# A change to a kernel

A Trainium2 kernel in Tile. Each change is traced through the code before it is run; then its result is given, and at the end why.

## The inputs

From the reference program:

~~~python
kernel_name = 'mk_hybrid_d2_jaxref_r8_1fa5bc'
~~~

The reference program's inputs, by name, type and shape:

~~~text
L0_attn_a_x: float32 [32, 256, 128]
L0_attn_a_ln_gamma: float32 [128]
L0_attn_a_ln_beta: float32 [128]
L0_attn_a_in_w_f: float32 [512, 128]
L0_attn_a_conv_w_f: float32 [256, 1, 4]
L0_attn_a_conv_b_f: float32 [256]
L0_attn_a_xp_w_f: float32 [40, 256]
L0_attn_a_dtp_w_f: float32 [256, 8]
L0_attn_a_dtp_b_f: float32 [256]
L0_attn_a_A_log_f: float32 [256, 16]
L0_attn_a_D_f: float32 [256]
L0_attn_a_out_w_f: float32 [128, 256]
L0_attn_a_in_w_b: float32 [512, 128]
L0_attn_a_conv_w_b: float32 [256, 1, 4]
L0_attn_a_conv_b_b: float32 [256]
L0_attn_a_xp_w_b: float32 [40, 256]
L0_attn_a_dtp_w_b: float32 [256, 8]
L0_attn_a_dtp_b_b: float32 [256]
L0_attn_a_A_log_b: float32 [256, 16]
L0_attn_a_D_b: float32 [256]
L0_attn_a_out_w_b: float32 [128, 256]
L0_attn_a_proj_w: float32 [128, 256]
L0_attn_a_proj_b: float32 [128]
L0_attn_b_A: float32 [128, 128]
L0_attn_b_B: float32 [128, 128]
L0_attn_b_C: float32 [128, 128]
L0_attn_b_gamma: float32 [128]
L0_attn_b_beta: float32 [128]
L0_ffn_dw_kernel: float32 [128, 1, 3]
L0_ffn_dw_bias: float32 [128]
L0_ffn_pw_w: float32 [128, 128]
L0_ffn_pw_b: float32 [128]
L0_ffn_router_w: float32 [8, 128]
L0_ffn_router_b: float32 [8]
L0_ffn_expert_w: float32 [8, 128, 128]
L0_ffn_expert_b: float32 [8, 128]
L0_ffn_out_w: float32 [128, 128]
L0_ffn_out_b: float32 [128]
L0_ffn_norm_w: float32 [128]
L0_ffn_ff_down_w: float32 [32, 128]
L0_ffn_ff_down_b: float32 [32]
L0_ffn_ff_up_w: float32 [128, 32]
L0_ffn_ff_up_b: float32 [128]
L1_attn_a_qkv_w: float32 [128, 384]
L1_attn_a_qkv_b: float32 [384]
L1_attn_a_rq_w: float32 [128, 32]
L1_attn_a_rq_b: float32 [32]
L1_attn_a_rkv_w: float32 [128, 64]
L1_attn_a_rkv_b: float32 [64]
L1_attn_a_rout_w: float32 [32, 128]
L1_attn_a_rout_b: float32 [128]
L1_attn_a_out_w: float32 [128, 128]
L1_attn_a_out_b: float32 [128]
L1_attn_a_gl_w: float32 [8, 1]
L1_attn_a_gr_w: float32 [8, 1]
L1_attn_b_Wq: float32 [128, 128]
L1_attn_b_Wk: float32 [128, 128]
L1_attn_b_Wv: float32 [128, 128]
L1_attn_b_Wo: float32 [128, 128]
L1_ffn_ln_gamma: float32 [128]
L1_ffn_ln_beta: float32 [128]
L1_ffn_router_w: float32 [128, 8]
L1_ffn_gate_up_w: float32 [8, 128, 1024]
L1_ffn_down_w: float32 [8, 512, 128]
L1_ffn_shared_gate_up_w: float32 [128, 256]
L1_ffn_shared_down_w: float32 [128, 128]
~~~

## The kernel

This version passes the check below. Parts that the changes do not touch are left out, as marked.

~~~python
from contextlib import ExitStack, nullcontext
from typing import Any, NamedTuple
import ml_dtypes
import numpy as np
import concourse.bacc as bacc
import concourse.bass as bass
import concourse.tile as tile
from concourse import mybir
from concourse._compat import with_exitstack
from concourse.bass_utils import run_bass_kernel_spmd
F32 = mybir.dt.float32
BF16 = mybir.dt.bfloat16
I32 = mybir.dt.int32
U32 = mybir.dt.uint32
AF = mybir.ActivationFunctionType
ALU = mybir.AluOpType
AX = mybir.AxisListType
PSUM = bass.MemoryType.PSUM
P = 128
B, L = 32, 256
NT = B * L
CH = 512
NCH = NT // CH
DI, DS, DTR, DCONV = 256, 16, 8, 4
E = 8
H, HD = 16, 8
LH, NLAT = 4, 64
FF = 512
ROWS = NT
BLK = 256
NBLK = 2 * NT // BLK + E - 1
FILL = 30 * 3 * P
SPARE = -(-(E * ROWS + (E - 1) * BLK) // FILL) * FILL
RW = P + 2
NEG = -1.0e30
SCALE = float(1.0 / np.sqrt(HD))
# ... lines 37 to 42 left out
    def __init__(self):
        self.parts, self.at, self.n = [], {}, 0
    def add(self, name, a):
        a = np.asarray(a)
        a = a.reshape(a.shape[0], -1)
        self.parts.append(a)
        self.at[name] = (self.n, a.shape[0], a.shape[1])
        self.n += a.shape[1]
    def array(self, rows):
        out = np.zeros((rows, self.n), np.float32)
        for (start, r, w), a in zip(self.at.values(), self.parts):
            out[:r, start : start + w] = a
        return out
    def view(self, t, name):
        start, r, w = self.at[name]
        return t[0:r, start : start + w]
def halves(v):
    v = np.asarray(v)
    return np.moveaxis(v.reshape(2, P, *v.shape[1:]), 0, 1)
def col(v):
    return np.asarray(v).reshape(-1, 1)
def spaced(w, x):
    w = np.asarray(w)
    out = np.zeros((w.shape[0], 8, 16), np.float32)
    out[:, :, :HD] = w.reshape(w.shape[0], 2, 8, HD)[:, x]
    return out.reshape(w.shape[0], P)
def pack_inputs(i):
    mam, com, att, row, taps = (Packed() for _ in range(5))
    turn = np.arange(DI).reshape(2, 32, 4).transpose(0, 2, 1).reshape(DI)
# ... lines 72 to 155 left out
def shape_constants():
# ... lines 157 to 163 left out
    c1.add("rev", np.tile(np.arange(E, 0, -1, dtype=np.float32), (P, 4)))
# ... lines 165 to 177 left out
    c1.add("region", np.tile(np.arange(E, dtype=np.float32) * ROWS, (P, 1)))
# ... lines 179 to 192 left out
    half = HD // 2
    inv = np.float32(10000.0) ** (-np.arange(half, dtype=np.float32) * np.float32(2.0) / np.float32(HD))
    ang = (np.arange(L, dtype=np.float32)[:, None] * inv[None]).astype(np.float32)
    at = (feat % HD) // 2
# ... lines 197 to 205 left out
    def add_mask(allowed, reps):
        return np.tile(np.where(allowed, 0.0, NEG), (1, reps))
    q1 = q + P
    first = (k < q)[:, :P]
# ... lines 210 to 224 left out
def hybrid_kernel(ctx: ExitStack, tc, x_d, out_d, d, packs):
    nc = tc.nc
    mam, com, att, row, tap, cst, cst1 = (packs[k] for k in ("mam", "com", "att", "row", "tap", "cst", "cst1"))
    keep = ctx.enter_context(tc.tile_pool(name="keep", bufs=1))
    xs = [keep.tile([P, CH], F32, name=f"x{c}") for c in range(NCH)]
    cst_t = keep.tile([P, cst.n], F32, name="cst_t")
    row_t = keep.tile([P, row.n], F32, name="row_t")
    nc.sync.dma_start(cst_t, d["cst"])
    for c in range(NCH):
        nc.sync.dma_start(xs[c], x_d[:, c * CH : (c + 1) * CH])
    nc.scalar.dma_start(row_t, d["row"].partition_broadcast(P))
    late_t = {}
    def K(name):
        return cst.view(cst_t, name) if name in cst.at else cst1.view(late_t["cst1"], name)
    def W(name):
        return com.view(late_t["com"], name) if name in com.at else att.view(late_t["att"], name)
    def R(name):
        s, _, w = row.at[name]
        return row_t[:, s : s + w]
    ident = K("ident")
    def two(ap):
        return ap.rearrange("p (b t) -> p b t", b=2)
    def spread(pool, ps, sq, eps):
        vps = ps.tile([P, CH], F32, tag="m", name="vps")
        for t in range(4):
            nc.tensor.matmul(vps[:, t : t + 1], sq[:, t * P : (t + 1) * P], K("mean"), start=True, stop=True)
        var = pool.tile([P, 4], F32, tag="ln_var", name="var")
        nc.vector.tensor_scalar_add(var, vps[:, 0:4], eps)
        rstd = pool.tile([P, 4], F32, tag="ln_rstd", name="rstd")
# ... lines 254 to 256 left out
        rb = ps.tile([P, CH], F32, tag="m", name="rb")
        for t in range(4):
            nc.tensor.transpose(rb[:, t * P : (t + 1) * P], rstd[:, t : t + 1].to_broadcast([P, P]), ident)
        return rb
    def norm(pool, ps, src, bufs):
        cps = ps.tile([P, CH], F32, tag="m", name="cps")
        nc.tensor.matmul(cps, K("center"), src, start=True, stop=True)
        sq = pool.tile([P, CH], F32, tag="ln_sq", name="sq", bufs=bufs)
        nc.scalar.activation(sq, cps, AF.Square)
        xc = pool.tile([P, CH], F32, tag="ln_xc", name="xc", bufs=bufs)
        nc.scalar.copy(xc, cps)
        yield
        rb = yield from spread(pool, ps, sq, 1e-5)
        return xc, rb
    def pipeline(make, every, count=NCH, beside=None, newest=False):
        active, c, n = [], 0, 0
        while c < count or active:
            if c < count and n % every == 0:
                active.append(make(c))
                c += 1
            n += 1
            for g in active[::-1] if newest else list(active):
                if next(g, "end") == "end":
                    active.remove(g)
                if beside:
                    beside()
    with ExitStack() as ph:
        wp = ph.enter_context(tc.tile_pool(name="mw", bufs=1))
        mam_t = wp.tile([P, mam.n], F32, name="mam_t")
        nc.scalar.dma_start(mam_t, d["mam"])
        def M(name):
            return mam.view(mam_t, name)
        wconv, wout, A, skip = {}, {}, {}, {}
        with tc.tile_pool(name="mtap", bufs=1) as tp, tc.tile_pool(name="mprep", bufs=2, space=PSUM) as pp:
            tap_t = tp.tile([P, tap.n], F32, name="tap_t")
            nc.scalar.dma_start(tap_t, d["tap"].partition_broadcast(P))
            for k, s in enumerate("fb"):
                wconv[s] = wp.tile([P, DCONV, DI], F32, name="wconv" + s)
# ... lines 295 to 298 left out
                ea = tp.tile([P, 32], F32, name="ea" + s)
                nc.scalar.activation(ea, M("A_log" + s), AF.Exp)
                A[s] = wp.tile([P, 32], F32, name="A" + s)
                nc.vector.tensor_scalar_mul(A[s], ea, -1.0)
                wout[s] = wp.tile([P, 2, P], F32, name="wout" + s)
                skip[s] = wp.tile([P, 2, P], F32, name="skip" + s)
                pw = M("proj").rearrange("p (h o) -> p h o", h=2)[:, k, :]
                for h in range(2):
                    wps = pp.tile([P, CH], F32, tag="w", name="wps")
                    nc.tensor.matmul(wps[:, 0:P], M("out" + s)[:, h * P : (h + 1) * P], pw, start=True, stop=True)
                    nc.vector.tensor_copy(wout[s][:, h, :], wps[:, 0:P])
                    nc.vector.tensor_scalar_mul(skip[s][:, h, :], M("turn"), M("D" + s)[:, h : h + 1])
        PAD = DCONV - 1
        NX = DTR + 2 * DS + 1
        p2 = ph.enter_context(tc.tile_pool(name="m2", bufs=2))
        ps = ph.enter_context(tc.tile_pool(name="mps", bufs=2, space=PSUM))
        dram = ph.enter_context(tc.tile_pool(name="mdram", bufs=2, space=bass.MemoryType.DRAM))
        xpad = [wp.tile([P, 2, L + 2 * PAD], F32, name=f"xpad{k}") for k in range(2)]
# ... lines 317 to 319 left out
        ones = wp.tile([1, CH], F32, name="ones")
        nc.gpsimd.memset(ones, 1.0)
        outs, turn, scan = {}, [0], [None]
        def behind_scans():
            return tc.issue_after(scan[0].ins) if scan[0] else nullcontext()
        dAs = [ps.tile([P, 2, CH], F32, name=f"dA{k}", bufs=1) for k in range(2)]
        nought = wp.tile([P, 4, 1], F32, name="nought")
        nc.gpsimd.memset(nought, 0.0)
        def firsts(dA):
            return dA.rearrange("p k (b t) -> p (k b) t", b=2)[:, :, 0:1]
        nc.vector.memset(firsts(dAs[1]), 0.0)
        def rows_of(ap, at, dims, n_rows):
            return bass.AP(ap.tensor, ap.offset + at * CH, [[a * CH, n] for a, n in dims] + [[1, n_rows * CH]])
        def unit(k):
            c, s = k // 2, "fb"[k % 2]
            x, xnp = xs[c], xpad[c % 2]
            def pair():
                return ps.tile([P, 2, CH], F32, tag="m", name="m", bufs=1)
            def both(tag, bufs):
                return p2.tile([P, 2, CH], F32, tag=tag, name=tag, bufs=bufs)
            if s == "f":
                m = pair()
                nc.tensor.matmul(m[:, 0, :], K("center"), x, start=True, stop=True)
                sq = p2.tile([P, CH], F32, tag="ln_sq", name="sq", bufs=1)
                nc.scalar.activation(sq, m[:, 0, :], AF.Square)
                xc = p2.tile([P, CH], F32, tag="ln_xc", name="xc", bufs=1)
# ... lines 346 to 351 left out
                var = p2.tile([P, 8], F32, tag="ln_var", name="var")
                with behind_scans():
                    nc.vector.tensor_scalar_add(var[:, 0:4], vps[:, 0:4], 1e-5)
                    nc.vector.tensor_scalar(var[:, 4:8], vps[:, 0:4], 1.0 + 1e-5, 1e-10, ALU.mult, ALU.add)
                rstd = p2.tile([P, 8], F32, tag="ln_rstd", name="rstd")
                nc.gpsimd.tensor_tensor(rstd, var, K("mhalf"), ALU.pow)
# ... lines 358 to 360 left out
                for n in range(2):
                    for t in range(4):
                        nc.tensor.transpose(
                            m[:, n, t * P : (t + 1) * P],
                            rstd[:, 4 * n + t : 4 * n + t + 1].to_broadcast([P, P]),
                            ident,
                        )
                yield
                xin = p2.tile([P, CH], F32, tag="xin", name="xin", bufs=1)
# ... lines 370 to 372 left out
                xg = p2.tile([P, CH], F32, tag="ln_sq", name="xg", bufs=1)
                nc.vector.scalar_tensor_tensor(xg, xc, M("g"), m[:, 1, :], ALU.mult, ALU.mult)
                nc.scalar.activation(xnp[:, :, PAD : PAD + L], two(xg), AF.Identity, bias=M("b"))
                yield
            else:
                for _ in range(5):
                    yield
            m = pair()
            for h in range(2):
                for j in range(DCONV):
                    at = j if s == "f" else 2 * PAD - j
                    nc.tensor.matmul(
                        m[:, h, :],
                        wconv[s][:, j, h * P : (h + 1) * P],
                        xnp[:, :, at : at + L],
                        start=(j == 0),
                        stop=False,
                    )
                nc.tensor.matmul(
                    m[:, h, :], M("conv_b" + s)[:, h * P : (h + 1) * P], ones, start=False, stop=True
                )
                yield
# ... lines 395 to 399 left out
            for h in range(2):
                nc.tensor.matmul(m[0:NX, 0, :], xp[:, h, :], act[:, h, :], start=(h == 0), stop=(h == 1))
            xdbl = p2.tile([NX, CH], F32, tag="xdbl", name="xdbl")
            nc.scalar.activation(xdbl, m[0:NX, 0, :], AF.Identity, bias=M("one_row"))
            xdbl_d = dram.tile([2 * DS, CH], F32, tag="xdbl_d", name="xdbl_d")
            nc.sync.dma_start(xdbl_d, xdbl[DTR : DTR + 2 * DS, :])
            yield
            delta, du = both("delta", 1), both("du", 1)
            m = pair()
            for h in range(2):
                nc.tensor.matmul(m[:, h, :], M("dtp" + s)[:, h * P : (h + 1) * P], xdbl, start=True, stop=True)
            nc.scalar.activation(du, m, AF.Relu)
            nc.scalar.activation(delta, m, AF.Abs)
# ... lines 413 to 428 left out
            for n, t in (("delta", delta), ("du", du)):
                wide_d[n] = dram.tile([DI, CH], F32, tag=n + "_d", name=n + "_d")
# ... lines 431 to 442 left out
            nc.scalar.activation(gate, m, AF.Silu)
            bc = {}
            for n, at in (("B", 0), ("C", DS)):
                bc[n] = p2.tile([P, 4, CH], F32, tag="bc" + n, name="bc" + n)
                nc.sync.dma_start(
                    bc[n].rearrange("p g t -> p (g t)"), rows_of(xdbl_d, at, ((0, 32), (4, 4)), 4)
                )
            for _ in range(4):
                yield
            def load(h):
                out = []
                for n in ("delta", "du"):
                    t = p2.tile([P, 4, CH], F32, tag="wide" + n, name="wide" + n)
                    nc.sync.dma_start(
                        t.rearrange("p k t -> p (k t)"), rows_of(wide_d[n], h * P, ((4, 32), (0, 4)), 4)
                    )
                    out.append(t)
                return out
            wide = [load(0)]
            for _ in range(6):
                yield
            due, yps = [], {}
            def sum_up(i, prods):
                h, first = i // 8, i % 8 == 0
                if first:
                    yps[h] = ps.tile([P, CH], F32, tag="y", name="yps")
                    nc.tensor.matmul(
                        yps[h], skip[s][:, h, :], act[:, h, :], start=True, stop=False, skip_group_check=True
                    )
                for k in range(2):
                    at = 64 * (i % 2) + 32 * k
                    nc.tensor.matmul(
                        yps[h][at : at + 32, :],
                        K("states"),
                        prods[:, k, :],
                        start=False,
                        stop=(i % 8 > 5),
                        skip_group_check=True,
                        tile_position=(0, at),
                    )
            def gated(h):
                yg = p2.tile([P, CH], F32, tag=f"yg{s}{h}", name="yg", bufs=1)
                with behind_scans():
                    nc.vector.tensor_mul(yg, yps[h], gate[:, h, :])
                outs[s, h] = yg
            for i in range(19):
                if i < 16:
                    h, g, half = i // 8, i // 2 % 4, i % 2
                    if i == 2:
                        wide.append(load(1))
                    dw, duw = wide[h]
                    dA = dAs[i % 2]
                    if i % 4 != 1:
                        nc.scalar.copy(firsts(dA), nought)
                    for k in range(2):
                        at = 2 * i + k
                        steps = dw[:, 2 * half + k, :]
                        a = dA[:, k, :] if s == "f" else dA[:, 1 - k, :]
                        steps = steps if s == "f" else steps[:, ::-1]
                        nc.scalar.activation(
                            two(a)[:, :, 1:L], two(steps)[:, :, 1:L], AF.Exp, scale=A[s][:, at : at + 1]
                        )
                    dBu = p2.tile([P, 2, CH], F32, tag="dBu", name="dBu", bufs=4)
                    nc.gpsimd.tensor_mul(
                        dBu, duw[:, 2 * half : 2 * half + 2, :], bc["B"][:, g, :].unsqueeze(1).to_broadcast([P, 2, CH])
                    )
                    weights = bc["C"][:, g, :].unsqueeze(1).to_broadcast([P, 2, CH])
                    hs = dBu if i % 4 == 3 else dA
                    def flat(t, back=s == "b"):
                        t = t.rearrange("p k t -> p (k t)")
                        return t[:, ::-1] if back else t
                    out = flat(hs) if i % 4 == 3 else flat(hs, False)
                    scan[0] = nc.vector.tensor_tensor_scan(out, flat(dA, False), flat(dBu), 0.0, ALU.mult, ALU.add)
                    if i % 4 == 3:
                        prods = dBu
                        due.append((i + 1, lambda t=dBu, w=weights: nc.gpsimd.tensor_mul(t, t, w)))
                    else:
                        states = dA if s == "f" else dA[:, ::-1, ::-1]
                        prods = p2.tile([P, 2, CH], F32, tag="prod", name="pr", bufs=3)
                        nc.vector.tensor_mul(prods, states, weights)
                    due.append((i + 2, lambda i=i, t=prods: sum_up(i, t)))
                    if i % 8 == 7:
# ... lines 525 to 535 left out
        pipeline(unit, 16, 2 * NCH)
    late = ctx.enter_context(tc.tile_pool(name="late", bufs=1))
    routes = ctx.enter_context(tc.tile_pool(name="routes", bufs=1))
    rows_pool = ctx.enter_context(tc.tile_pool(name="rows", bufs=1, space=bass.MemoryType.DRAM))
    rows_in = [rows_pool.tile([SPARE, RW], F32, name=f"rows_in{n}") for n in range(2)]
    rows_out = rows_pool.tile([1 + 2 * NT + NBLK * BLK, P], F32, name="rows_out")
    late_t["cst1"] = late.tile([P, cst1.n], F32, name="cst1_t")
    late_t["att"] = late.tile([P, att.n], F32, name="att_t")
    mask_t = late.tile([P, d["masks"].shape[1]], BF16, name="mask_t")
# ... lines 545 to 548 left out
    ep = early.enter_context(tc.tile_pool(name="early", bufs=1))
    late_t["com"] = ep.tile([P, com.n], F32, name="com_t")
    nc.scalar.dma_start(late_t["com"], d["com"])
    n = SPARE // 30
    zero = ep.tile([P, n // P // 3 * RW], F32, name="zero")
    nc.gpsimd.memset(zero, 0.0)
    unfilled = [r[k * n : (k + 1) * n, :] for r in rows_in for k in range(30)]
    def fill(count):
        for part in unfilled[:count]:
            nc.sync.dma_start(
                part.rearrange("(p j r) f -> p j (r f)", p=P, j=3),
                zero.unsqueeze(1).to_broadcast([P, 3, n // P // 3 * RW]),
            )
        del unfilled[:count]
    identb = mask_t[:, 0:P]
    pwf = late.tile([P, 3, P], F32, name="pwf")
    pwb = late.tile([P, 1], F32, name="pwb")
    rqbs = late.tile([32, 1], F32, name="rqbs")
    with tc.tile_pool(name="prep", bufs=1, space=PSUM) as pp:
        for j in range(3):
            nc.vector.tensor_scalar_mul(pwf[:, j, :], W("pw"), W("dw")[:, j : j + 1])
        bps = pp.tile([P, CH], F32, name="bps")
        nc.tensor.matmul(bps[:, 0:1], W("pw"), W("dw_b"), start=True, stop=True)
        nc.vector.tensor_add(pwb, bps[:, 0:1], W("pw_b"))
    nc.vector.tensor_scalar_mul(rqbs, W("rq_b"), SCALE)
    def l0_ffn(c, pool, ps, pads):
        x, xp = xs[c], pads[c % len(pads)]
        def tile(tag, bufs=3, rows=P):
            return pool.tile([rows, CH], F32, tag=tag, name=tag, bufs=bufs)
        def new(tag, shape=(P, 4, E)):
            return pool.tile(list(shape), F32, tag="rt_" + tag, name="rt_" + tag)
        def wide(ap):
            return ap.unsqueeze(2).to_broadcast([P, 4, E])
        def bank(tag="m"):
            return ps.tile([P, CH], F32, tag=tag, name=tag)
# ... lines 584 to 601 left out
        nc.vector.tensor_add(
            lg,
            lps[:, 0 : 4 * E].rearrange("p (t e) -> p t e", t=4),
            R("rt0_b").unsqueeze(1).to_broadcast([P, 4, E]),
        )
        def best(v, tag):
            top = new("top" + tag, (P, 4))
            nc.vector.tensor_reduce(top, v, AX.X, ALU.max)
            eq = new("eq" + tag)
            nc.vector.tensor_tensor(eq, v, wide(top), ALU.is_equal)
            nc.vector.tensor_mul(eq, eq, rev)
            first = new("first" + tag, (P, 4))
            nc.vector.tensor_reduce(first, eq, AX.X, ALU.max)
            one = new("one" + tag)
            nc.vector.tensor_tensor(one, eq, wide(first), ALU.is_equal)
            return top, one
        top1, one1 = best(lg, "1")
        yield
        rest = new("rest")
        nc.vector.scalar_tensor_tensor(rest, one1, -3.0e38, lg, ALU.mult, ALU.add)
        top2, one2 = best(rest, "2")
        gap = new("gap", (P, 4))
# ... lines 624 to 627 left out
        w1, w2 = new("w1", (P, 4)), new("w2", (P, 4))
        nc.vector.tensor_scalar(w1, th, -0.5, 0.5, ALU.mult, ALU.add)
        nc.vector.tensor_scalar(w2, th, 0.5, 0.5, ALU.mult, ALU.add)
        nc.vector.tensor_mul(one1, one1, wide(w1))
        nc.vector.tensor_mul(one2, one2, wide(w2))
# ... lines 633 to 637 left out
        for e in range(E):
# ... lines 639 to 643 left out
            for t in range(4):
                nc.tensor.transpose(wps[:, t * P : (t + 1) * P], rw[:, t, e : e + 1].to_broadcast([P, P]), ident)
            if e == 0:
                nc.vector.tensor_mul(comb, ye, wps)
# ... lines 648 to 674 left out
    def padded(pool, n):
        out = [pool.tile([P, 2, L + 2], F32, name=f"xp{k}") for k in range(n)]
        for t in out:
            nc.gpsimd.memset(t[:, :, 0:2], 0.0)
        return out
    NG = 2
    GB, GC = B // NG, NCH // NG
    class Recurrence:
        def __init__(self, pool, g):
            self.g = g
            self.xin = pool.tile([P, GB, L], F32, name=f"xin{g}")
            self.hs = pool.tile([P, L, GB], F32, name=f"hs{g}")
        def enter(self, c, pool, ps):
            at = 2 * (c % GC)
            xc, rb = yield from norm(pool, ps, xs[c], 2)
            nc.vector.tensor_mul(self.xin[:, at : at + 2, :], two(xc), two(rb))
            yield
        def chain(self, ps):
            n = CH // GB
            for t in range(L):
                j = t % n
                if j == 0:
                    hps = ps.tile([P, n, GB], F32, tag=f"h{self.g}", name="hps", bufs=1)
# ... lines 698 to 711 left out
        def leave(self, c, pool, ps):
            at = 2 * (c % GC)
            yps = ps.tile([P, CH], F32, tag="m", name="yps")
# ... lines 715 to 717 left out
            o = pool.tile([P, CH], F32, tag="ro", name="o", bufs=2)
# ... lines 719 to 725 left out
        def __init__(self, rate):
            self.rate, self.due, self.chains = rate, 0.0, []
        def begin(self, chain):
            self.chains.append(chain)
        def step(self):
            chain = self.chains.pop(0)
            if next(chain, "end") != "end":
                self.chains.append(chain)
                return True
            return False
        def __call__(self):
            self.due = min(self.due + self.rate, 2.0)
            while self.chains and self.due >= 1.0:
                self.due -= 1.0
                self.step()
        def end(self, chain):
            while chain in self.chains:
                self.step()
    def first_layer():
        with ExitStack() as ph:
            p1 = ph.enter_context(tc.tile_pool(name="l1", bufs=1))
            p2 = ph.enter_context(tc.tile_pool(name="l2", bufs=2))
            ps = ph.enter_context(tc.tile_pool(name="lps", bufs=6, space=PSUM))
# ... lines 749 to 753 left out
            def before(c):
                g = c // GC
                yield from l0_ffn(c, p2, ps, pads)
                yield from groups[g].enter(c, p2, ps)
                done.add(c)
                if done >= set(range(g * GC, (g + 1) * GC)):
                    beside.begin(chains[g])
            def behind(c):
                if c == GC:
                    beside.end(chains[1])
                yield from groups[c // GC].leave(c, p2, ps)
                yield from l0_ffn(c, p2, ps, pads)
# ... lines 766 to 768 left out
    T = 4
    def rows(r):
        return slice(32 * r, 32 * r + 32)
    def add_mask(o, m):
        nc.tensor.matmul(o, identb, m, start=True, stop=False, skip_group_check=True)
    def keep_where(e, n, base, sign):
        nc.gpsimd.affine_select(
            e, e, [[0, n], [sign, P]], ALU.is_gt, 0.0, base=base, channel_multiplier=-sign
        )
    def by_parity(pool, src, tag, bufs):
        t = pool.tile([P, 2, CH], F32, tag=tag, name=tag, bufs=bufs)
        for j in range(2):
            nc.vector.tensor_scalar_mul(t[:, j, :], src, K("par")[:, j : j + 1])
        return t
    def attend(pools, qT, kT, kb, values, nms, masks, out):
        p2, p3, ps = pools
        m_q0, m_q1 = masks.first, masks.second
        def banks():
            return [ps.tile([P, CH], F32, tag="st", name="st", bufs=5) for r in range(T)]
# ... lines 788 to 838 left out
        for x in range(2):
            nt = ps.tile([P, CH], F32, tag="m", name="nt")
# ... lines 841 to 844 left out
            qn = p2.tile([P, CH], F32, tag="qn", name="qn", bufs=1)
# ... lines 846 to 854 left out
        def later_keys(x):
            e1 = p3.tile([P, T, 2, 2, P], F32, tag="e1", name="e1")
# ... lines 857 to 872 left out
        def earlier_keys(x, b):
            k0, cut = slice(b * L, b * L + P), slice(b * L, (b + 1) * L)
            e0 = p3.tile([P, T, 2, L], F32, tag="e0", name="e0")
# ... lines 876 to 902 left out
        def finish(x, av, e0, e1):
            weigh(av, x, 1, e0, e1)
            t = p2.tile([P, CH], F32, tag=f"avs{x}", name=f"avs{x}", bufs=1)
            nc.scalar.copy(t, av)
            avs.append(t)
        last = None
        for x in range(2):
# ... lines 910 to 919 left out
            av = ps.tile([P, CH], F32, tag="av", name="av", bufs=1)
# ... lines 921 to 926 left out
        dps = ps.tile([P, CH], F32, tag="m", name="dps")
        for x in range(2):
            nc.tensor.matmul(dps, K(f"den{x}"), avs[x], start=(x == 0), stop=(x == 1))
        rden = p2.tile([P, CH], F32, tag="rden", name="rden", bufs=1)
# ... lines 931 to 933 left out
        ops = ps.tile([P, CH], F32, tag="m", name="ops")
# ... lines 935 to 938 left out
    def attention_buffers(pool):
        vbs, nms = [], []
        for n in range(8):
            v = pool.tile([P, H, 32], F32, name=f"vb{n}")
# ... lines 943 to 947 left out
        for n in range(4):
            m = pool.tile([P, 2 * P], F32, name=f"nm{n}")
            nc.gpsimd.memset(m, 0.0)
            nms.append(m)
        def of(c):
            k = 4 * (c % 2)
            return [vbs[k : k + 2], vbs[k + 2 : k + 4]], [nms[0:2], nms[2:4]]
        return of
    def project_values(ps, src, weight, bias, vb):
        for j in range(2):
            vps = ps.tile([P, CH], F32, tag="m", name="vps")
            nc.tensor.matmul(vps[:, 0:P], src[:, j * P : (j + 1) * P], weight, start=True, stop=True)
            flat = vb[j].rearrange("p h f -> p (h f)")
            diag = bass.AP(flat.tensor, flat.offset, [list(flat.ap[0]), [64, 8], [48, 2], [1, HD]])
            v3 = vps[:, 0:P].rearrange("p (g i f) -> p g i f", g=8, i=2)
            if bias is None:
                nc.vector.tensor_copy(diag, v3)
            else:
                nc.vector.tensor_add(diag, v3, bias.rearrange("p (g i f) -> p g i f", g=8, i=2))
# ... lines 967 to 970 left out
    def l1_ffn(n_ffn):
        taken = routes.tile([P, E], F32, name=f"taken{n_ffn}")
# ... lines 973 to 975 left out
        def apart(i, group, reason):
            tc.declare_no_dep(i.ins, group=group, reason=reason)
            tc.add_to_no_dep_group(group, i.ins)
            written[group].append(i)
        def after_all(i, group):
            data = mybir.DependencyInfo(mybir.DependencyClass.Sync, mybir.DependencyReason.DATA)
            for w in written[group]:
                tc.add_manual_dep(i.ins, w.ins.name, data, reason="it reads what any of them wrote")
        def swiglu(g_ps, u_ps, s, hh):
            nc.vector.tensor_scalar(s, g_ps, -10.0, 10.0, ALU.max, ALU.min)
            nc.scalar.activation(s, s, AF.Silu)
            nc.vector.tensor_mul(hh, s, u_ps)
        def send(c, pool, ps):
            x = xs[c]
            def new(tag, shape=(P, 4, E)):
                return pool.tile(list(shape), F32, tag="rt_" + tag, name="rt_" + tag, bufs=1)
            def wide(ap):
                return ap.unsqueeze(2).to_broadcast([P, 4, E])
            rev = K("rev").rearrange("p (t e) -> p t e", t=4)
            def best(v, tag):
                top = new("top" + tag, (P, 4))
                nc.vector.tensor_reduce(top, v, AX.X, ALU.max)
                eq = new("eq" + tag)
                nc.vector.tensor_tensor(eq, v, wide(top), ALU.is_equal)
                nc.vector.tensor_mul(eq, eq, rev)
                first = new("first" + tag, (P, 4))
                nc.vector.tensor_reduce(first, eq, AX.X, ALU.max)
                one = new("one" + tag)
                nc.vector.tensor_tensor(one, eq, wide(first), ALU.is_equal)
                return top, one
            cps = ps.tile([P, CH], F32, tag="m", name="cps")
            nc.tensor.matmul(cps, K("center"), x, start=True, stop=True)
            sq = pool.tile([P, CH], F32, tag="rt_a", name="sq", bufs=1)
            nc.scalar.activation(sq, cps, AF.Square)
            xc = pool.tile([P, CH], F32, tag="rt_b", name="xc", bufs=1)
            nc.scalar.copy(xc, cps)
            yield
            vps = ps.tile([P, CH], F32, tag="m", name="vps")
# ... lines 1014 to 1021 left out
            rb = ps.tile([P, CH], F32, tag="m", name="rb")
            for t in range(4):
                nc.tensor.transpose(rb[:, t * P : (t + 1) * P], rstd[:, t : t + 1].to_broadcast([P, P]), ident)
            xn = pool.tile([P, CH], F32, tag="rt_a", name="xn", bufs=1)
# ... lines 1026 to 1028 left out
            lps = ps.tile([P, CH], F32, tag="m", name="lps")
# ... lines 1030 to 1035 left out
            tps = ps.tile([P, 4, P], F32, tag="m", name="tps")
            for t in range(4):
                nc.tensor.transpose(tps[:, t, :], xn[:, t * P : (t + 1) * P], ident)
            xt = pool.tile([P, 4, 2, RW], F32, tag="rt_b", name="xt", bufs=1)
# ... lines 1040 to 1044 left out
            g_ps = ps.tile([P, CH], F32, tag="m", name="g_ps")
            nc.tensor.matmul(g_ps, W("sgu")[:, 0:P], xn, start=True, stop=True)
            u_ps = ps.tile([P, CH], F32, tag="m", name="u_ps")
            nc.tensor.matmul(u_ps, W("sgu")[:, P : 2 * P], xn, start=True, stop=True)
            hh = pool.tile([P, CH], F32, tag="rt_s", name="hh", bufs=1)
# ... lines 1050 to 1052 left out
            acc = ps.tile([P, CH], F32, tag="m", name="acc")
# ... lines 1054 to 1071 left out
            nps = ps.tile([P, CH], F32, tag="m", name="nps")
# ... lines 1073 to 1082 left out
            slot = pool.tile([P, 8], U32, tag="rt_slot", name="slot", bufs=1)
# ... lines 1084 to 1095 left out
        def blocks():
            with ExitStack() as ph:
                p1 = ph.enter_context(tc.tile_pool(name="g1", bufs=1))
                p2 = ph.enter_context(tc.tile_pool(name="g2", bufs=2))
                p3 = ph.enter_context(tc.tile_pool(name="g3", bufs=3))
                ps = ph.enter_context(tc.tile_pool(name="gps", bufs=2, space=PSUM))
                def line(name, n):
                    return p1.tile([1, n], F32, name=name)
# ... lines 1104 to 1106 left out
                def table(rows, cols):
                    return big[:, 0 : rows * cols].rearrange("p (a b) -> p a b", a=rows)
                def down(ap, cols):
                    return ap.unsqueeze(2).to_broadcast([1, ap.shape[1], cols])
                def across(ap, rows):
                    return ap.unsqueeze(1).to_broadcast([1, rows, ap.shape[1]])
# ... lines 1113 to 1125 left out
                first = p1.tile([1, NBLK], I32, name="first")
                nc.vector.scalar_tensor_tensor(done, eb, float(ROWS), done, ALU.mult, ALU.add)
                nc.vector.tensor_copy(first, done)
                which = p1.tile([1, NBLK], I32, name="which")
# ... lines 1130 to 1132 left out
                BT = BLK // P
                def block(n):
# ... lines 1135 to 1137 left out
                    gu = p3.tile([P, 2 * FF], F32, tag="gu", name="gu", bufs=4)
                    nc.sync.dma_start(gu.unsqueeze(1), d["gu"][bass.ds(e, 1), :, :].rearrange("e p f -> p e f"))
                    dn = p3.tile([P, FF // P, P], F32, tag="dn", name="dn", bufs=6)
# ... lines 1141 to 1144 left out
                    xr = p3.tile([P, BT, RW], F32, tag="xr", name="xr", bufs=6)
# ... lines 1146 to 1149 left out
                    xps = ps.tile([P, BT, P], F32, tag="m", name="xps")
                    for t in range(BT):
                        nc.tensor.transpose(xps[:, t, :], xr[:, t, 0:P], ident)
                    xb = p2.tile([P, BLK], F32, tag="xb", name="xb", bufs=3)
                    nc.scalar.copy(xb, xps.rearrange("p t q -> p (t q)"))
                    to = p2.tile([P, BT], F32, tag="to", name="to", bufs=8)
                    nowhere = K("nowhere")[:, BT * n : BT * (n + 1)]
                    nc.vector.scalar_tensor_tensor(to, xr[:, :, P + 1], 0.0, nowhere, ALU.is_equal, ALU.mult)
                    goes = p2.tile([P, BT], U32, tag="goes", name="goes", bufs=8)
# ... lines 1159 to 1161 left out
                    hh = p2.tile([P, FF // P, BLK], F32, tag="hh", name="hh", bufs=3)
                    for k in range(0, FF // P, 2):
                        banks = []
                        for n_gu in range(2):
                            o = ps.tile([P, 2, BLK], F32, tag="gu"[n_gu], name="gu"[n_gu] + "_ps")
# ... lines 1167 to 1170 left out
                        s = p3.tile([P, 2, BLK], F32, tag="s", name="s")
# ... lines 1172 to 1174 left out
                    yps = ps.tile([P, BT, P], F32, tag="y", name="yps")
# ... lines 1176 to 1184 left out
                    y = p2.tile([P, BT, P], F32, tag="y", name="y", bufs=4)
# ... lines 1186 to 1193 left out
        def fetch(c, pool, ps, wait):
            x = xs[c]
            ys = pool.tile([P, 4, 2, P], F32, tag="ys", name="ys")
# ... lines 1197 to 1203 left out
            tps = ps.tile([P, CH], F32, tag="m", name="tps")
# ... lines 1205 to 1209 left out
    def l1_attn_a(send):
        with ExitStack() as ph:
            p1 = ph.enter_context(tc.tile_pool(name="a1", bufs=1))
            p2 = ph.enter_context(tc.tile_pool(name="a2", bufs=2))
            p3 = ph.enter_context(tc.tile_pool(name="a3", bufs=2))
            ps = ph.enter_context(tc.tile_pool(name="aps", bufs=2, space=PSUM))
            buffers = attention_buffers(p1)
            bq, bk = p1.tile([P, 2], F32, name="bq"), p1.tile([P, 2], F32, name="bk")
# ... lines 1218 to 1220 left out
            def latents(xin, lat):
                pool4 = p2.tile([P, 2 * NLAT], F32, tag="pool4", name="pool4")
                nc.vector.tensor_reduce(pool4, xin.rearrange("p (l f) -> p l f", f=4), AX.X, ALU.add)
                pool8 = p2.tile([P, 2, 2, NLAT], F32, tag="pool8", name="pool8")
# ... lines 1225 to 1227 left out
                rps = ps.tile([P, CH], F32, tag="m", name="rps")
                nc.tensor.matmul(rps[0:32, :], W("rq"), xin, start=True, stop=True)
                rq = p2.tile([32, CH], F32, tag="rq", name="rq", bufs=1)
                nc.scalar.activation(rq, rps[0:32, :], AF.Identity, bias=rqbs, scale=SCALE)
                yield
                kps = ps.tile([P, CH], F32, tag="m", name="kps")
                nc.tensor.matmul(kps[0:32, 0 : 2 * NLAT], W("rkv")[:, 0:32], pool4, start=True, stop=True)
                rk = p2.tile([32, 2 * NLAT], F32, tag="rk", name="rk")
                nc.scalar.activation(rk, kps[0:32, 0 : 2 * NLAT], AF.Identity, bias=W("rk_b"), scale=0.25)
                rkbs, rvbs = [], []
                for b in range(2):
                    rkb = p2.tile([32, LH, NLAT], F32, tag="rkb", name="rkb")
# ... lines 1240 to 1246 left out
                for b in range(2):
                    vps = ps.tile([P, CH], F32, tag="m", name="vps")
# ... lines 1249 to 1255 left out
                    rv = p2.tile([P, 32], F32, tag="rv", name="rv")
                    nc.vector.scalar_tensor_tensor(rv, vps[:, 0:32], 0.25, R("rv_b"), ALU.mult, ALU.add)
                    rvb = p2.tile([P, 2, 32], F32, tag="rvb", name="rvb")
# ... lines 1259 to 1265 left out
                def spread(ap):
                    return ap.unsqueeze(2).to_broadcast([P, 2 * LH, NLAT])
                prs, pts = [], []
                for b in range(2):
                    sps = ps.tile([P, CH], F32, tag="m", name="sps")
# ... lines 1271 to 1280 left out
                    nmax = p2.tile([P, 2 * LH], F32, tag="lnmax", name="nmax")
                    nc.vector.tensor_reduce(nmax, s3, AX.X, ALU.max, negate=True)
                    pr = p2.tile([P, 2 * LH, NLAT], F32, tag="lpr", name="pr")
# ... lines 1284 to 1287 left out
                for b in range(2):
                    pr = prs[b]
                    den = p2.tile([P, 2 * LH], F32, tag="lden", name="den")
# ... lines 1291 to 1294 left out
                for b in range(2):
                    tps = ps.tile([P, 2, L], F32, tag="m", name="tps")
# ... lines 1297 to 1304 left out
                    pt = p2.tile([P, 2, L], F32, tag="lpt", name="pt")
# ... lines 1306 to 1308 left out
                lps = ps.tile([P, CH], F32, tag="m", name="lps")
# ... lines 1310 to 1321 left out
            def chunk(c):
                x = xs[c]
                xin = p2.tile([P, CH], F32, tag="xin", name="xin", bufs=2)
# ... lines 1325 to 1328 left out
                for y in range(2):
                    for n, full, bias in (("q", qT, bq), ("k", kT, bk)):
                        pps = ps.tile([P, CH], F32, tag="m", name="pps")
                        nc.tensor.matmul(pps, W(f"a{n}{y}"), xin, start=True, stop=True)
                        t = p2.tile([P, CH], F32, tag=f"{n}T{y}", name=f"{n}T{y}", bufs=2 if n == "q" else 3)
# ... lines 1334 to 1340 left out
                local = p2.tile([P, CH], F32, tag="local", name="local", bufs=1)
                lat = p2.tile([32, CH], F32, tag="lat", name="lat", bufs=1)
                side = latents(xin, lat)
                vbs, nms = buffers(c)
                def values(b):
                    project_values(ps, xin[:, b * L : (b + 1) * L], W("wv"), R("bv"), vbs[b])
                    return vbs[b]
# ... lines 1348 to 1354 left out
                rps = ps.tile([P, CH], F32, tag="m", name="rps")
                nc.tensor.matmul(rps, W("rout"), lat, start=True, stop=True)
                rem = p2.tile([P, CH], F32, tag="rem", name="rem", bufs=1)
                nc.scalar.activation(rem, rps, AF.Identity, bias=W("rout_b"))
                yield
                gps = ps.tile([P, CH], F32, tag="m", name="gps")
                nc.tensor.matmul(gps, W("gl"), local, start=True, stop=False)
                nc.tensor.matmul(gps, W("gr"), rem, start=False, stop=True)
                gt = p2.tile([P, CH], F32, tag="rden", name="gt", bufs=1)
# ... lines 1364 to 1370 left out
                ops = ps.tile([P, CH], F32, tag="m", name="ops")
# ... lines 1372 to 1376 left out
    def l1_attn_b(fetch, send):
        with ExitStack() as ph:
            p1 = ph.enter_context(tc.tile_pool(name="c1", bufs=1))
            p2 = ph.enter_context(tc.tile_pool(name="c2", bufs=2))
            p3 = ph.enter_context(tc.tile_pool(name="c3", bufs=2))
            ps = ph.enter_context(tc.tile_pool(name="cps", bufs=2, space=PSUM))
            buffers = attention_buffers(p1)
            def chunk(c):
                x = xs[c]
                yield from fetch(c, p2, ps, 4)
                xin = p2.tile([P, CH], F32, tag="xin", name="xin", bufs=2)
# ... lines 1388 to 1391 left out
                for y in range(2):
                    for n in "qk":
                        t = p2.tile([P, CH], F32, tag=f"rot{n}{y}", name=f"rot{n}{y}", bufs=2 if n == "q" else 3)
                        u = p2.tile([P, CH], F32, tag="rot2", name="u")
                        for w, tab, dst in ((f"W{n}{y}", "cos" + n, t), (f"W{n}s{y}", "sin" + n, u)):
                            rps = ps.tile([P, CH], F32, tag="m", name="rps")
# ... lines 1398 to 1406 left out
                o = p2.tile([P, CH], F32, tag="o", name="o")
                vbs, nms = buffers(c)
                def values(b):
                    project_values(ps, xin[:, b * L : (b + 1) * L], W("Wv"), None, vbs[b])
                    return vbs[b]
# ... lines 1412 to 1414 left out
                ops = ps.tile([P, CH], F32, tag="m", name="ops")
# ... lines 1416 to 1428 left out
    with tc.tile_pool(name="last", bufs=4) as p, tc.tile_pool(name="lastps", bufs=2, space=PSUM) as ps:
        def leave(c):
            yield from fetch1(c, p, ps, 3)
            nc.sync.dma_start(out_d[:, c * CH : (c + 1) * CH], xs[c])
        pipeline(leave, 1)
def kernel(**inputs):
# ... lines 1435 to 1451 left out
    d = {
        n: nc.dram_tensor(f"in_{n}", a.shape, BF16 if n == "masks" else F32, kind="ExternalInput").ap()
        for n, a in arrays.items()
    }
    out = nc.dram_tensor("out_0", (P, NT), F32, kind="ExternalOutput").ap()
# ... lines 1457 to 1463 left out
~~~

## The check

Each version is built for the chip and then run in the instruction-level simulator with its race detector on. The run must end, and the outputs must be finite and agree with the reference within bounds. A version can fail by a data race, a semaphore race, a deadlock, NaN or inf, wrong values, a read of memory that it has not written, or a refusal by the build. The simulator fills memory that was never written with NaN and refuses most reads of bytes that still belong to an earlier tile. Tile gives a tile its slot at its first write; tiles of one tag take their slots in the order in which the code first writes them, while other ready work may be reordered; a deadlock over slots is found when the kernel is built.

## Change 1, to the kernel above

~~~diff
--- before.py
+++ after.py
@@ -323,11 +323,18 @@
         def behind_scans():
             return tc.issue_after(scan[0].ins) if scan[0] else nullcontext()
         dAs = [ps.tile([P, 2, CH], F32, name=f"dA{k}", bufs=1) for k in range(2)]
+        dA1 = ps.tile([P, 1, CH], F32, name="dA_one", bufs=1)
         nought = wp.tile([P, 4, 1], F32, name="nought")
         nc.gpsimd.memset(nought, 0.0)
         def firsts(dA):
             return dA.rearrange("p k (b t) -> p (k b) t", b=2)[:, :, 0:1]
-        nc.vector.memset(firsts(dAs[1]), 0.0)
+        nc.vector.memset(firsts(dA1), 0.0)
+        ITEMS = [
+            (h, 2 * gg + odd, k, n)
+            for h in range(2)
+            for gg in range(2)
+            for odd, k, n in ((0, 0, 2), (0, 2, 1), (1, 0, 2), (0, 3, 1), (1, 2, 2))
+        ]
         def rows_of(ap, at, dims, n_rows):
             return bass.AP(ap.tensor, ap.offset + at * CH, [[a * CH, n] for a, n in dims] + [[1, n_rows * CH]])
         def unit(k):
@@ -399,7 +406,7 @@
             m = pair()
             for h in range(2):
                 nc.tensor.matmul(m[0:NX, 0, :], xp[:, h, :], act[:, h, :], start=(h == 0), stop=(h == 1))
-            xdbl = p2.tile([NX, CH], F32, tag="xdbl", name="xdbl")
+            xdbl = p2.tile([NX, CH], F32, tag="xdbl", name="xdbl", bufs=1)
             nc.scalar.activation(xdbl, m[0:NX, 0, :], AF.Identity, bias=M("one_row"))
             xdbl_d = dram.tile([2 * DS, CH], F32, tag="xdbl_d", name="xdbl_d")
             nc.sync.dma_start(xdbl_d, xdbl[DTR : DTR + 2 * DS, :])
@@ -463,20 +470,20 @@
                 yield
             due, yps = [], {}
             def sum_up(i, prods):
-                h, first = i // 8, i % 8 == 0
-                if first:
-                    yps[h] = ps.tile([P, CH], F32, tag="y", name="yps")
+                h, _, k0, count = ITEMS[i]
+                if i % 10 == 0:
+                    yps[h] = ps.tile([P, CH], F32, tag="y", name="yps", bufs=1)
                     nc.tensor.matmul(
                         yps[h], skip[s][:, h, :], act[:, h, :], start=True, stop=False, skip_group_check=True
                     )
-                for k in range(2):
-                    at = 64 * (i % 2) + 32 * k
+                for k in range(count):
+                    at = 32 * (k0 + k)
                     nc.tensor.matmul(
                         yps[h][at : at + 32, :],
                         K("states"),
                         prods[:, k, :],
                         start=False,
-                        stop=(i % 8 > 5),
+                        stop=(i % 10 in (7, 9)),
                         skip_group_check=True,
                         tile_position=(0, at),
                     )
@@ -485,43 +492,49 @@
                 with behind_scans():
                     nc.vector.tensor_mul(yg, yps[h], gate[:, h, :])
                 outs[s, h] = yg
-            for i in range(19):
-                if i < 16:
-                    h, g, half = i // 8, i // 2 % 4, i % 2
+            def flat(t, back):
+                t = t.rearrange("p k t -> p (k t)")
+                return t[:, ::-1] if back else t
+            for i in range(len(ITEMS) + 3):
+                if i < len(ITEMS):
+                    h, g, k0, count = ITEMS[i]
                     if i == 2:
                         wide.append(load(1))
                     dw, duw = wide[h]
-                    dA = dAs[i % 2]
-                    if i % 4 != 1:
+                    alone = count == 1
+                    if alone:
+                        dA = dA1
+                    else:
+                        dA = dAs[turn[0] % 2]
+                        turn[0] += 1
                         nc.scalar.copy(firsts(dA), nought)
-                    for k in range(2):
-                        at = 2 * i + k
-                        steps = dw[:, 2 * half + k, :]
-                        a = dA[:, k, :] if s == "f" else dA[:, 1 - k, :]
+                    for k in range(count):
+                        at = 16 * h + 4 * g + k0 + k
+                        steps = dw[:, k0 + k, :]
+                        a = dA[:, k if s == "f" else count - 1 - k, :]
                         steps = steps if s == "f" else steps[:, ::-1]
                         nc.scalar.activation(
                             two(a)[:, :, 1:L], two(steps)[:, :, 1:L], AF.Exp, scale=A[s][:, at : at + 1]
                         )
-                    dBu = p2.tile([P, 2, CH], F32, tag="dBu", name="dBu", bufs=4)
+                    back = s == "b"
+                    dBu = p2.tile([P, count, CH], F32, tag=f"dBu{count}", name="dBu", bufs=3)
                     nc.gpsimd.tensor_mul(
-                        dBu, duw[:, 2 * half : 2 * half + 2, :], bc["B"][:, g, :].unsqueeze(1).to_broadcast([P, 2, CH])
-                    )
-                    weights = bc["C"][:, g, :].unsqueeze(1).to_broadcast([P, 2, CH])
-                    hs = dBu if i % 4 == 3 else dA
-                    def flat(t, back=s == "b"):
-                        t = t.rearrange("p k t -> p (k t)")
-                        return t[:, ::-1] if back else t
-                    out = flat(hs) if i % 4 == 3 else flat(hs, False)
-                    scan[0] = nc.vector.tensor_tensor_scan(out, flat(dA, False), flat(dBu), 0.0, ALU.mult, ALU.add)
-                    if i % 4 == 3:
+                        dBu, duw[:, k0 : k0 + count, :], bc["B"][:, g, :].unsqueeze(1).to_broadcast([P, count, CH])
+                    )
+                    weights = bc["C"][:, g, :].unsqueeze(1).to_broadcast([P, count, CH])
+                    out = flat(dBu, back) if alone else flat(dA, False)
+                    scan[0] = nc.vector.tensor_tensor_scan(
+                        out, flat(dA, False), flat(dBu, back), 0.0, ALU.mult, ALU.add
+                    )
+                    if alone:
                         prods = dBu
                         due.append((i + 1, lambda t=dBu, w=weights: nc.gpsimd.tensor_mul(t, t, w)))
                     else:
-                        states = dA if s == "f" else dA[:, ::-1, ::-1]
+                        states = dA[:, ::-1, ::-1] if back else dA
                         prods = p2.tile([P, 2, CH], F32, tag="prod", name="pr", bufs=3)
                         nc.vector.tensor_mul(prods, states, weights)
                     due.append((i + 2, lambda i=i, t=prods: sum_up(i, t)))
-                    if i % 8 == 7:
+                    if i % 10 == 9:
                         due.append((i + 3, lambda h=h: gated(h)))
                 for n, f in due:
                     if n == i:
@@ -533,7 +546,7 @@
                     nc.tensor.matmul(m[:, 0, :], wout[q][:, h, :], outs[q, h], start=(n == 0), stop=(n == 3))
                 nc.vector.scalar_tensor_tensor(x, m[:, 0, :], M("proj_b"), x, ALU.add, ALU.add)
                 yield
-        pipeline(unit, 16, 2 * NCH)
+        pipeline(unit, 20, 2 * NCH)
     late = ctx.enter_context(tc.tile_pool(name="late", bufs=1))
     routes = ctx.enter_context(tc.tile_pool(name="routes", bufs=1))
     rows_pool = ctx.enter_context(tc.tile_pool(name="rows", bufs=1, space=bass.MemoryType.DRAM))
~~~

### Trace

1. Hunks in order.
 - Setup: adds PSUM tile `dA_one` ([P,1,CH], bufs=1). The one-time zeroing moves from `dAs[1]` to `dA1`, and `ITEMS` is added.
 - `xdbl`: bufs goes from 2 to 1.
 - `sum_up`: indexed through `ITEMS`; tag "y" gets bufs=1; `at` and `stop` are recomputed.
 - Main loop: 23 trips. Pairs of states alternate in `dAs` by `turn[0]`; single states use `dA1`. Tag "dBu" (4 slots) becomes "dBu2" and "dBu1" (3 slots each). The nought copy runs for every pair.
 - `pipeline(unit, 16, ...)` becomes 20.

2. PSUM space. One [P,CH] fp32 tile is 2048 B, one bank.
 - Before: "m" 2, "y" 2, `dAs` 2×2 = 4, total 8.
 - After: "m" 2, "y" 1, `dAs` 4, `dA_one` 1, total 8.
 - The pool "mprep" closes before "mps" opens. The banks are exactly full, and the passing count was already 8, so no hidden tag holds another bank.

3. SBUF space. "dBu" was 4×4096 = 16384 B. It becomes 3×4096 + 3×2048 = 18432 B, +2048. "xdbl" loses one slot of 512×4 = 2048 B. The net change is 0 B per partition.

4. Does `ITEMS` cover every state once?
 - h=0, gg=0: (g0,k0=0,2), (g0,2,1), (g1,0,2), (g0,3,1), (g1,2,2).
 - So g0 gets rows 0,1,2,3 and g1 gets rows 0,1,2,3. gg=1 gives g2 and g3 likewise. That makes 10 items per h, 20 in all.
 - `at = 16 * h + 4 * g + k0 + k`: the old `2 * i + k` with i = 8h+2g+half is 16h+4g+2half+k. With k0 = 2·half the values agree. Item 19 (h1,g3,k0=2) gives 30 and 31, inside the 32 columns of `A[s]`.
 - `steps = dw[:, k0 + k, :]` and `duw[:, k0 : k0 + count, :]` pick the same rows.

5. Where do the sums land? `at = 32 * (k0 + k)`. The old `64 * (i % 2) + 32 * k` is 32·(2half+k), which is the same. Singles at k0=2 go to rows 64-95 and at k0=3 to 96-127. Both are legal column tiles matching the output's start partition.

6. Accumulation flags. The skip matmul at `i % 10 == 0` has start=True over all 128 partitions and 512 columns, so all four quadrants' bits are cleared, then set. Later matmuls add. Within ten items, quadrants 0 and 1 are last written by item 7 (g3,0,2). Quadrant 2 is written by 1,4,6,9 and quadrant 3 by 3,4,8,9. The stops at 7 and 9 fit every last write. The Trainium skill's PSUM page also says that the last flag has no observable effect on hardware.

7. Are the zeros at sequence starts always there?
 - Pairs: the scan's out is `flat(dA, False)`, which overwrites columns 0 and 256 of each row. `nc.scalar.copy(firsts(dA), nought)` now runs before every pair, and firsts is [P,4,1] like `nought`.
 - Singles: `firsts(dA1)` is [P,2,1], columns 0 and 256, zeroed once. Exp writes only 1:L of each sequence, and the scan writes `flat(dBu, back)`. Nothing overwrites the zeros, and `dA_one` owns its bank throughout the phase.
 - `dAs[1]` lost its memset, but its first user is the second pair, item 2, which copies first. Columns 1..255 and 257..511 are filled by exp, so no unwritten column is read.

8. Backward direction, count 2. `a = dA[:, count - 1 - k, :]` holds reversed steps, so flat position 0 is the last k at the last time. `flat(dBu, True)` starts at the same element. `states = dA[:, ::-1, ::-1]` restores natural order for `weights`. For count 1, index 0 is used, and out and data1 share one reversed view in place, element on element, as the old i%4==3 branch did. Forward uses no reversal at all.

9. Operand legality. The scan reads one PSUM tensor (`dA`) and one SBUF tensor (`dBu`), within VectorE's limit of one PSUM input. GpSimd multiplies touch only `dBu`, `duw` and `bc`, all SBUF. The ScalarE and VectorE writes to PSUM are fp32. The broadcast to [P,1,CH] is well formed.

10. With one "y" slot, can it lock?
 - `gated(0)` is appended at i=9 for 12; `sum_up(10)` is appended at i=10 for 12. The list runs in append order, so the last read of `yps[0]` precedes the first write of `yps[1]`.
 - `gated(0)` is queued behind scan 12. Does scan 12 need `sum_up(10)`? Pairs run 0,2,4,5,7,9,10,12. Its dA was last used by item 9. Its dBu2 slot was item 5's, freed by scan 5. The prod for 9 reuses 4's and the prod for 10 reuses 5's. Item 11's dBu1 reuses 3's slot, freed by `sum_up(3)`. None reaches item 10's sum, so there is no cycle.
 - Prod 15 does reuse 10's slot: sum_up(10) after gated(0) after scan 12, all earlier.

11. Across units. If both directions spend equal yields before the loop (partly hidden; the `range(5)` branch suggests it), unit k at i=22 meets unit k+1 at i=2. `pipeline` steps the older first, so `gated(1)` (19+3=22, the last trip of 23) is traced before the next `yps[0]`. Its behind_scans edge points at k+1's item 1. That item needs dBu1 from item 13, and prod 0 of k+1 takes item 15's slot. Both are freed by sums of unit k due at 15 and 17.

12. Other rings.
 - `load(0)` of k+1 is traced six yields before its loop, at k's i=14, after item 9, the last reader of wide[0]. `load(1)` at i=2 takes the slot of the previous unit's load(1), read last at its item 19.
 - `xdbl` has its visible readers (one DMA, the dtp matmuls) early in its own unit, about 20 steps before the next write.
 - yg for "f" is read in the "b" unit's tail, near the next unit's i=3, before that unit's `gated(0)` at 12.

13. Stagger 20 moves the tail's `m = pair()` against unit k+2's convolution pair, one slot. A release waits for all accessors, so the later pair waits. That would cycle only if the convolution's reader needed k's tail, for instance with a single `act` slot. The `act` allocation is left out and no printed line shows such a need.

14. `turn` already exists as `[0]`. Any hidden use would only change which dA bank is picked. Each pair restores its own zeros and dependencies follow the tile, so values do not change. The lambdas bind `t`, `w`, `i` and `h` by default arguments, so late calls see the right tiles.

15. Weighing. Coverage, reversal, zero columns, flags, banks and bytes all agree. The riskiest new access is the reuse of the single "y" bank between `gated(0)` and `sum_up(10)`, closed by the append order in `due` and by scan 12 not needing item 10's sum. What remains is the unseen pair and `act` alignment. The forecast is a pass.

Verdict before the run: it passes the check (chance of passing: 88 in 100).

### Result

The version passed the check. It also gave the right result on a Trainium2 chip.

## Why change 1 passed

A near version deadlocked:

~~~text
DeadlockException: Deadlock detected!
Tile dA1_164 (needed by I-281, InstTensorCopy from kernel.py::510) is waiting for a slot of tag 'dA1' (without tag= or offset=, a tile's tag is its name) of pool 'mps' (bufs=1); all of that tag's slots are held by dA1_165.
Tile yps_426 (needed by I-427, InstMatmult from kernel.py::476) is waiting for a slot of tag 'y' of pool 'mps' (bufs=1); all of that tag's slots are held by yps_289.
Tile dBu_411 (needed by I-412, InstTensorTensor from kernel.py::521) is waiting for a slot of tag 'dBu1' of pool 'm2' (bufs=3); all of that tag's slots are held by dBu_300, dBu_342, dBu_364.
[cut]
~~~

From that version to this one:

~~~diff
--- before.py
+++ after.py
@@ -324,5 +324,5 @@
             return tc.issue_after(scan[0].ins) if scan[0] else nullcontext()
         dAs = [ps.tile([P, 2, CH], F32, name=f"dA{k}", bufs=1) for k in range(2)]
-        dA1 = ps.tile([P, 1, CH], F32, name="dA1", bufs=1)
+        dA1 = ps.tile([P, 1, CH], F32, name="dA_one", bufs=1)
         nought = wp.tile([P, 4, 1], F32, name="nought")
         nc.gpsimd.memset(nought, 0.0)
~~~

The riskiest line is the new allocation `dA1 = ps.tile([P, 1, CH], F32, name="dA_one", bufs=1)`. It has no `tag=`, and the message states the rule: "without tag= or offset=, a tile's tag is its name". The neighbouring `name=f"dA{k}"` already makes the tags `dA0` and `dA1` in the same pool.

In the near version the new tile was also named "dA1", so two tiles that both live through the whole phase shared one slot. `nc.vector.memset(firsts(dA1), 0.0)` writes the single-state tile first. The message then shows dA1_164, needed by the InstTensorCopy I-281, waiting for the slot held by dA1_165. Likely dA1_164 is `dAs[1]` and I-281 is the first `nc.scalar.copy(firsts(dA), nought)` on it. Later items still need the holder, so the slot cannot be released. The waits on `y` and `dBu1` are likely consequences, since this version keeps both rings unchanged and passes.

The name "dA_one" gives a third tag and the eighth bank: `m` 2, `y` 1, `dA0` 2, `dA1` 2, `dA_one` 1. The Python variable is still called `dA1`, which is harmless because the tag comes from the name string. The near version's deadlock was found at build, so no program existed to reach a chip. This version also ran correctly on one.

The trace in hindsight. The forecast was right, but the near version's risk was not tested. Steps 2 and 7 gave `dA_one` its own bank ("`dA_one` owns its bank throughout the phase"). That is true, but they did not compare its name with `dA0` and `dA1`, which is what makes it true. Step 14 dealt with reuse of `turn`, not of tile names.

Step 10 is false at "Its dBu2 slot was item 5's, freed by scan 5". The pairs run 0, 2, 4, 5, 7, 9, 10, 12, so with three slots item 12 takes item 7's, freed by scan 7. The no-cycle conclusion stands.

Steps 11 to 13 rested partly on left-out yields and on the unseen `act` allocation. The pass settles that these cause no deadlock here, and that the single `y` and `xdbl` slots suffice.

To carry over. When a change adds a long-lived tile without `tag=` to a pool, compare its name string with every tag in that pool, whether it comes from `tag=` or from a name, expanding f-strings such as `f"dA{k}"`. With `bufs=1` in an SBUF or PSUM pool, two such tiles of one name that must both stay live deadlock at build.
